# A change to a kernel

A Trainium2 kernel in raw Bass. Each change is traced through the code before it is run; then its result is given, and at the end why.

## The inputs

From the reference program:

~~~python
kernel_name = 'mk_gnn_resnorm_d2_gnn_r8_74b7f2'
~~~

The reference program's inputs, by name, type and shape:

~~~text
x: float32 [12500, 128]
src: int32 [400000]
dst: int32 [400000]
edge_attr_64: float32 [400000, 64]
L0_gnn_W1: float32 [128, 192]
L0_gnn_b1: float32 [128]
L0_gnn_W2: float32 [128, 128]
L0_gnn_b2: float32 [128]
L0_gnn_Wih: float32 [384, 128]
L0_gnn_bih: float32 [384]
L0_gnn_Whh: float32 [384, 128]
L0_gnn_bhh: float32 [384]
L1_gnn_weight: float32 [128, 128]
L1_gnn_root_weight: float32 [128, 128]
L1_gnn_bias: float32 [128]
~~~

## The kernel

This version passes the check below. Parts that the changes do not touch are left out, as marked.

~~~python
from contextlib import ExitStack
import concourse.bass as bass
from concourse import mybir
fp32 = mybir.dt.float32
fp16 = mybir.dt.float16
int32 = mybir.dt.int32
ALU = mybir.AluOpType
ACT = mybir.ActivationFunctionType
AX = mybir.AxisListType
NODES, EDGES, D, DE = 12500, 400000, 128, 64
P = 128
TILES = EDGES // P
BT = 5
BLOCKS = TILES // BT
BE = BT * P
# ... lines 16 to 36 left out
WB = 7
# ... lines 38 to 51 left out
GB = 10
PAIRS = GB // 2
PH = 32
PT = 5
PN = PT * P
# ... lines 57 to 72 left out
class Place:
# ... lines 74 to 76 left out
    def sb(self, name, shape, dt=fp32):
        return self.ctx.enter_context(self.nc.sbuf_tensor(self.prefix + name, shape, dt))
    def ps(self, name, cols=512):
        return self.ctx.enter_context(self.nc.psum_tensor(self.prefix + name, [P, cols], fp32))
    def sem(self, name):
        sem = self.ctx.enter_context(self.nc.semaphore(self.prefix + name))
        Place.taken.append(sem.num)
        return sem
    def sems(self, name, n):
        return [self.sem(f"{name}{k}") for k in range(n)]
class Shared:
    pass
def reach(eng, sem, value):
    if not isinstance(value, int) or value > 0:
        eng.wait_ge(sem, value)
class Step:
    def __init__(self, i, c, un=UN):
        self.i, self.c, self.un = i, c, un
    def times(self, n, plus=0):
        return self.i * (n * self.un) + (n * self.c + plus)
    def turn(self, ring, n, back=0):
        return self.i * (n * (self.un // ring)) + n * (self.c // ring + 1 - back)
# ... lines 99 to 110 left out
def prologue(nc, h):
# ... lines 112 to 123 left out
    with ExitStack() as ctx:
# ... lines 125 to 130 left out
        c1, lo = dst4[:].bitcast(fp32), src4[:].bitcast(fp32)
# ... lines 132 to 141 left out
        before, less, prev = m.sb("before", [C, LOS]), m.sb("less", [C, LOS]), m.sb("prev", [C, 1])
# ... lines 143 to 153 left out
        base, low = m.sb("base", [1, BLOCKS]), m.sb("low", [1, BLOCKS])
# ... lines 155 to 163 left out
        xt_in, src_in, dst_in = m.sems("xt_in", 2), m.sem("src_in"), m.sem("dst_in")
        samples_in, dst_col_in, w_in, kept_in, given = m.sem("samples_in"), m.sem("dst_col_in"), m.sem("w_in"), m.sem("kept_in"), m.sem("given")
        iotas, masks, w1b_zero = m.sem("iotas"), m.sem("masks"), m.sem("w1b_zero")
        y_ready, y_out, y_stored = m.sem("y_ready"), m.sem("y_out"), m.sems("y_stored", 2)
        hi_ready, c1_ready, lo_int, lo_ready = m.sem("hi_ready"), m.sem("c1_ready"), m.sem("lo_int"), m.sem("lo_ready")
        e_turned, e_out, e_stored, pad_ready = m.sem("e_turned"), m.sem("e_out"), m.sems("e_stored", 2), m.sem("pad_ready")
# ... lines 170 to 185 left out
        def _(sp):
# ... lines 187 to 206 left out
            for k in range(2):
                sp.dma_start(h.idx[k], h.src_idx[k * PH // 2:(k + 1) * PH // 2].rearrange("b p t -> p b t")).then_inc(h.idx_in[k], 16)
                sp.dma_start(h.ea[k][0:DE], h.ea_blocks[k:k + 1]).then_inc(h.ea_in[k], 16)
# ... lines 210 to 218 left out
        def _(act):
# ... lines 220 to 257 left out
            nc.scalar.copy(lo, src4[:]).then_inc(lo_ready, 1)
# ... lines 259 to 274 left out
        def _(pool):
# ... lines 276 to 308 left out
            for t in range(GT):
# ... lines 310 to 312 left out
                nc.gpsimd.indirect_dma_start(
                    out=wnd[t % 8][:].rearrange("p e s -> p (e s)"), out_offset=None, in_=h.E_wnd,
# ... lines 315 to 318 left out
            for c in range(4):
                for t in range(BT):
                    nc.gpsimd.indirect_dma_start(
                        out=h.yg[c][:, t, :], out_offset=None, in_=h.y,
                        in_offset=bass.IndirectOffsetOnAxis(ap=h.idx[0][:, c, t:t + 1], axis=0)).then_inc(h.gathered[c], 16)
            pool.wait_ge(cleared, 1)
        @block.vector
        def _(dve):
            V = nc.vector
            def edge_codes():
# ... lines 329 to 333 left out
                V.scalar_tensor_tensor(c1, dst4[:], float(C), hi4[:], ALU.mult, ALU.add).then_inc(c1_ready, 1)
            def sample_onehots():
# ... lines 336 to 343 left out
                for q in range(4):
                    part = slice(q * SQ, (q + 1) * SQ)
                    reach(dve, counted, q - 1)
# ... lines 347 to 353 left out
            def segment_keys():
                dve.wait_ge(dst_col_in, 32)
                V.tensor_tensor(h.seg_key[:].rearrange("p (b t) -> p b t", t=BT),
                                dcol[:].rearrange("p (b t) -> p b t", t=BT), wide(dbase[:], BT),
# ... lines 358 to 377 left out
            def running_sum():
# ... lines 379 to 382 left out
                V.tensor_tensor_scan(cum[:], hist2[:], zrow[:], 0.0, ALU.add, ALU.add).then_inc(scan, 1)
                dve.wait_ge(scan, 3)
                V.tensor_tensor(before[:], cum[:], hist2[:], ALU.subtract).then_inc(scan, 1)
            def first_edges():
# ... lines 387 to 389 left out
                V.tensor_scalar(less[:], before[:], prev[:, 0:1], -1.0, ALU.add, ALU.add).then_inc(scan, 1)
# ... lines 391 to 395 left out
            def keys(q):
# ... lines 397 to 399 left out
                reach(dve, key1_ready, q)
                V.scalar_tensor_tensor(far[:, 0:n], psc[q % 2][:, 0:n], float(-RW * 4 * P * q), iota98[:, 0:n],
                                       ALU.add, ALU.subtract).then_inc(key1_far, 1)
# ... lines 403 to 405 left out
                reach(dve, mask_used, q - 1)
# ... lines 407 to 409 left out
            def verdict():
# ... lines 411 to 416 left out
                V.tensor_reduce(rows[:], deg2[:].rearrange("p t e -> p (t e)"), AX.X, ALU.add).then_inc(picked, 1)
                dve.wait_ge(picked, 1)
                V.tensor_tensor(both[:], rows[:], h.caught[:], ALU.add).then_inc(picked, 1)
                dve.wait_ge(total, 1)
                V.tensor_tensor(okays[:], okays[:], psm[0:1, 448:449], ALU.add).then_inc(told, 1)
# ... lines 422 to 425 left out
            def folded_weights():
                dve.wait_ge(given, 80)
                V.tensor_copy(bsum[:, 0:D], bih[:, 0:D]).then_inc(sums, 1)
                V.tensor_tensor(bsum[:, D:3 * D], bih[:, D:3 * D], bhh[:, 0:2 * D], ALU.add).then_inc(sums, 1)
# ... lines 430 to 436 left out
                V.tensor_tensor(h.root1[:], h.root[:], h.ident[:], ALU.add).then_inc(kept, 1)
# ... lines 438 to 455 left out
        def _(pe):
            def y(k):
                pe.wait_ge(xt_in[k % 2], 16 * (k // 2 + 1))
                for n, (a, b) in enumerate(halves_of):
                    reach(pe, y_out, 2 * (k - 1) + n + 1)
# ... lines 461 to 464 left out
            def turn_codes(n):
                reach(pe, e_out, n - 1)
                for x, t in enumerate(pair_tiles(n)):
                    r = LASTQ if t == QS - 1 else P
                    for s, code in enumerate((c1, lo)):
# ... lines 470 to 489 left out
            def turn_windows(q):
                reach(pe, key1_far, q - 1)
                reach(pe, key2_ready, q - 1)
# ... lines 493 to 501 left out
                        last = nc.tensor.matmul(psh[:, 3 * t + k:3 * t + k + 1], mask[q % 2][:, k, x * P:(x + 1) * P],
                                                h.ones16[:, 0:1], start=True, stop=True)
                last.then_inc(mask_used, 1)
            pe.wait_ge(w_in, 16)
            y(0)
            pe.wait_ge(masks, 7)
            pe.wait_ge(c1_ready, 1)
            pe.wait_ge(lo_ready, 1)
            for k in range(1, NC):
                y(k)
                for n in pairs_at(k):
                    turn_codes(n)
                if 3 <= k <= 6:
                    count(k - 3)
                if k == 8:
                    halves()
                if k == 9:
                    rows_before()
                if k == 10:
                    turn_first()
            pe.wait_ge(given, 80)
            pe.wait_ge(y_out, 2 * NC)
            nc.tensor.matmul(psy[0][:, 0:3 * D], w2[:], wih[:], start=True, stop=True).then_inc(made, 1)
            nc.tensor.matmul(psy[1][0:1, 0:3 * D], b2[:], wih[:], start=True, stop=True).then_inc(made, 1)
            pe.wait_ge(e_out, EP)
            for q in range(QUADS):
                turn_windows(q)
                if q >= 1:
                    degrees(q - 1)
            degrees(QUADS - 1)
            pe.wait_ge(picked, 2)
            nc.tensor.matmul(psm[0:1, 448:449], both[:], h.ones[:, 0:1], start=True, stop=True).then_inc(total, 1)
class Phase:
    def __init__(self, i, p, tiles=PT, col=0):
# ... lines 536 to 541 stand in the diff
def units_of(k):
    first = sum(UNITS[x] for x in UNITS if x < k)
    return list(range(first, first + UNITS.get(k, 0)))
def strips_of(k):
    return [u // 2 for u in units_of(k) if u % 2 == 0]
def uses(x, n):
    return (n + AR - 1 - x) // AR
def block_loop(eng, body):
    for c in range(OPEN):
        body(Step(0, c))
    for c in range(OPEN, BLOCKS):
        p, k = divmod(c - OPEN, PH)
        body(Step(0, c), k, Phase(0, p))
def stream(nc, h):
    with ExitStack() as ctx:
# ... lines 557 to 563 stand in the diff
        row1 = [m.sb(f"row1{k}", [P, GB, RW], fp16) for k in range(2)]
        col1 = [m.sb(f"col1{k}", [P, GB, LOS], fp16) for k in range(2)]
# ... lines 566 to 576 stand in the diff
        inv = [m.sb(f"inv{k}", [P, 2]) for k in range(4)]
        mt, rr = [[yg[x][:, 2 * k:2 * k + 2, :] for k in range(2)] for x in range(2)]
        oo = [yg[2 + x][:, 2 * k:2 * k + 2, :] for x in range(2) for k in range(2)]
        out = [hid[x][:, 2 * k:2 * k + 2, :] for x in range(2) for k in range(2)]
        fst, fmv = m.sb("fst", [P, 2, 6]), [m.sb(f"fmv{k}", [P, 2, 2]) for k in range(2)]
        fstd, frstd, fmid = [[m.sb(f"{x}{k}", [P, 2]) for k in range(2)] for x in ("fstd", "frstd", "fmid")]
        tiny = m.sb("tiny", [P, 1])
        pse2 = m.ps("pse", 1024)
        pse = [pse2[:, 512 * k:512 * (k + 1)] for k in range(2)]
        psa = [m.ps(f"psa{k}") for k in range(3)]
        psw2, psw_third = m.ps("psw", 1024), m.ps("psw_third")
# ... lines 588 to 594 stand in the diff
        twin_ready, hot_ready, a_done, a_out = m.sem("twin_ready"), m.sem("hot_ready"), m.sem("a_done"), m.sem("a_out")
        ea_ready, cleared, rolled = m.sem("ea_ready"), m.sem("cleared"), m.sem("rolled")
        xt_in, deg_in, ones_set = m.sem("xt_in"), m.sem("deg_in"), m.sem("ones_set")
        xq_turned, xq_ready, g_done, rz_ready = m.sem("xq_turned"), m.sem("xq_ready"), m.sem("g_done"), m.sem("rz_ready")
        rh_done, t_ready, n_ready, mix = m.sem("rh_done"), m.sem("t_ready"), m.sem("n_ready"), m.sem("mix")
        v_done, stats, var_ready, std_ready = m.sem("v_done"), m.sem("stats"), m.sem("var_ready"), m.sem("std_ready")
        rstd_ready, xb_ready, hi_ready, z_ready = m.sem("rstd_ready"), m.sem("xb_ready"), m.sem("hi_ready"), m.sem("z_ready")
        x_turned, xtb_ready, r_done, r_ready = m.sem("x_turned"), m.sem("xtb_ready"), m.sem("r_done"), m.sem("r_ready")
        r_stored, strip_in, late_in = m.sem("r_stored"), m.sems("strip_in", RING), m.sems("late_in", RING)
        unit_done, unit_part, unit_added = m.sem("unit_done"), m.sem("unit_part"), m.sem("unit_added")
        r_in, inv_max, inv_ready, fmid_ready = m.sems("r_in", 2), m.sem("inv_max"), m.sem("inv_ready"), m.sem("fmid_ready")
        m_turned, mt_ready, prod_done, o_ready = m.sem("m_turned"), m.sem("mt_ready"), m.sem("prod_done"), m.sem("o_ready")
        fstats, fstd_ready, frstd_ready = m.sem("fstats"), m.sem("fstd_ready"), m.sem("frstd_ready")
        out_ready, out_stored = m.sem("out_ready"), m.sems("out_stored", 4)
        block = ctx.enter_context(nc.Block())
        LAST = [Phase(0, ITER), Phase(0, ITER + 1, 3, PN)]
        @block.sync
        def _(sp):
# ... lines 613 to 621 stand in the diff
                sp.wait_ge(g_done, ph.n(PT, 1))
                sp.dma_start(xt[:, 0:n], h.xT[:, bass.ds(ph.n(PN), n)]).then_inc(xt_in, 16)
                sp.dma_start(deg2[0:1, 0:n], h.deg[:, bass.ds(ph.n(PN), n)]).then_inc(deg_in, 16)
            def load_strip(ph, c, to, arrived):
                n, at = ph.tiles * (P // 2), ph.n(PN // 2)
                for e in range(2):
                    sp.dma_start(to[e::2, 0:ph.tiles, :],
                                 h.A[at // AG][e * C + c:e * C + c + 1, at % AG * LOS:(at % AG + n) * LOS].rearrange("a (t g l) -> (a g) t l", g=64, l=LOS)
                                 ).then_inc(arrived, 16)
            def store_r(ph):
                n = ph.tiles * P
                sp.wait_ge(r_ready, ph.n(1, 1))
                sp.dma_start(h.r[bass.ds(ph.n(PN), n), :].rearrange("(t p) f -> p t f", p=P), rb[:, 0:ph.tiles]).then_inc(r_stored, 16)
            def body(s, k=None, ph=None):
                if k == 0:
                    load_phase(ph)
                if s.c % (PH // 2) == 8 and s.c > PH // 2:
                    load_idx(s.back(-8), min(PH // 2, BLOCKS - s.c - 8))
                reach(sp, e_done, s.times(2, -2))
                if s.c >= 2:
                    sp.dma_start(ea[s.c % 2][0:DE], h.ea_blocks[bass.ds(s.times(1), 1)]).then_inc(ea_in[s.c % 2], 16)
                if k == 9:
                    for x in range(AR):
                        sp.wait_ge(a_stored[x], 16 * uses(x, PH * (ph.p + 1)))
                if k == 9 and ph.p == ITER:
                    load_phase(LAST[1])
                if k == 10 and ph.p == ITER:
                    sp.wait_ge(unit_done, ITER * TS + 1)
                    for c in range(RING - 1):
                        load_strip(ph, c, strip[c % RING], strip_in[c % RING])
                if k is not None and ph.p < ITER:
                    for c in strips_of(k + 1):
                        if c >= RING:
# ... lines 655 to 669 left out
                if c >= 2:
                    sp.wait_ge(o_ready, 2 * (c - 1))
                if c == (ITER + 1) * PN // LOS:
                    sp.wait_ge(r_stored, 16 * (ITER + 2) + 1)
                sp.dma_start(rr[c % 2], h.r[c * LOS:(c + 1) * LOS, :].rearrange("(e p) f -> p e f", e=2)).then_inc(r_in[c % 2], 16)
            def store_out(c):
                sp.wait_ge(out_ready, 2 * c + 2)
                sp.dma_start(h.out[c * LOS:(c + 1) * LOS, :].rearrange("(e p) f -> p e f", e=2), out[c % 4]
                             ).then_inc(out_stored[c % 4], 16)
            for c in range(RING - 1):
                load_late(c)
            sp.wait_ge(r_stored, 16 * (ITER + 1) + 1)
            for c in range(2):
                load_r(c)
            store_r(LAST[1])
            for c in range(C):
                if c + RING - 1 < C:
                    if c >= 1:
                        sp.wait_ge(unit_done, ITER * TS + 1 + 2 * c)
                    load_strip(LAST[0], c + RING - 1, strip[(c - 1) % RING], strip_in[(c - 1) % RING])
                    load_late(c + RING - 1)
                if c + 2 < C:
                    load_r(c + 2)
                if c >= 3:
                    store_out(c - 3)
            for c in range(C - 3, C):
                store_out(c)
            for x in range(4):
                sp.wait_ge(out_stored[x], 16 * ((C + 3 - x) // 4))
        @block.gpsimd
        def _(pool):
            def body(s, k=None, ph=None):
                if s.c < 4:
# ... lines 703 to 714 stand in the diff
            def store_a(s):
                act.wait_ge(a_out, s.times(PAIRS, PAIRS))
                at = s.c * GB
                act.dma_start(h.A[at // AG][:, at % AG * LOS:(at % AG + GB) * LOS],
# ... lines 719 to 725 stand in the diff
                    act.wait_ge(xq_turned, ph.n(1, 1))
                    for lo in range(0, T, 4):
                        hi = min(lo + 4, T)
                        last = nc.scalar.copy(xq[:, lo:hi, :], psw[lo // 4][:, 0:(hi - lo) * D].rearrange("p (t d) -> p t d", d=D))
                    last.then_inc(xq_ready, 1)
                if 3 <= k < 3 + T:
                    t = k - 3
                    act.wait_ge(g_done, ph.n(PT, t + 2))
                    nc.scalar.activation(rz[:, t, :], psw[(t + 2) % 3][:, D:3 * D], ACT.Sigmoid).then_inc(rz_ready, 1)
                if k == 8:
                    act.wait_ge(t_ready, ph.n(PT, T))
                    nc.scalar.activation(nn[:, 0:T], tt[:, 0:T], ACT.Tanh).then_inc(n_ready, 1)
                if k == 9:
                    act.wait_ge(var_ready, ph.n(1, 1))
                    nc.scalar.activation(std[:, 0:T], var[:, 0:T], ACT.Sqrt).then_inc(std_ready, 1)
                if k == 10:
                    act.wait_ge(xb_ready, ph.n(1, 1))
                    zz = z[1 if ph.col else 0]
                    if not ph.col:
                        act.wait_ge(unit_done, ph.n(TS, 1))
                    nc.scalar.activation(zz[:, 0:T, 0:D], xb[:, 0:T], ACT.Copy, scale=SCALE).then_inc(hi_ready, 1)
                if k == 11:
                    act.wait_ge(x_turned, ph.n(1, 1))
                    for lo in range(0, T, 4):
                        hi = min(lo + 4, T)
                        last = nc.scalar.copy(xtb[:, lo:hi, :], psw[lo // 4 + 1][:, 0:(hi - lo) * P].rearrange("p (t d) -> p t d", d=P))
                    last.then_inc(xtb_ready, 1)
            def body(s, k=None, ph=None):
                if s.c >= AR:
                    act.wait_ge(a_stored[s.c % AR], s.turn(AR, 16, 1))
                for j in range(PAIRS):
                    act.wait_ge(a_done, s.times(PAIRS, j + 1))
                    nc.scalar.copy(a_sb[s.c % AR][0:RW, j, :], psa[BANK[j]][0:RW, :]).then_inc(a_out, 1)
# ... lines 759 to 770 left out
            def keep_turned(c):
                act.wait_ge(m_turned, c + 1)
                reach(act, prod_done, c - 1)
                nc.scalar.copy(mt[c % 2], turn[c % 2][:, 0:2 * P].rearrange("p (e d) -> p e d", d=P)).then_inc(mt_ready, 1)
            def deviation(c):
                act.wait_ge(fstats, 4 * c + 4)
                nc.scalar.activation(fstd[c % 2][:], fmv[c % 2][:, :, 1], ACT.Sqrt, bias=tiny[:, 0:1]).then_inc(fstd_ready, 1)
            def norm(c):
                act.wait_ge(fmid_ready, c + 1)
                if c >= 4:
                    act.wait_ge(out_stored[c % 4], 16 * (c // 4))
                for e in range(2):
                    nc.scalar.activation(out[c % 4][:, e, :], oo[c % 4][:, e, :], ACT.Identity, bias=fmid[c % 2][:, e:e + 1],
                                         scale=frstd[c % 2][:, e:e + 1]).then_inc(out_ready, 1)
            for c in range(C + 3):
                if c < C:
                    keep_turned(c)
                if 2 <= c < C + 2:
                    deviation(c - 2)
                if c >= 3:
                    norm(c - 3)
            for x in range(AR):
                act.wait_ge(a_stored[x], 16 * uses(x, BLOCKS))
        @block.vector
        def _(dve):
            V = nc.vector
            regs = [dve.alloc_register(f"place{k}") for k in range(8)]
            seg_at = []
            def read_places(s, n):
                dve.load(regs[0:n], h.rel[0:1, bass.ds(s.times(1), n)])
                seg_at[:] = [dve.snap(r, min_val=0, max_val=ROOM) for r in regs[0:n]]
            def add_segment(s, at):
                dve.wait_ge(e_done, s.times(2, 4 if s.c < BLOCKS - 1 else 3))
                reach(dve, agg_done, s.times(1))
                V.tensor_tensor(acc[:, bass.ds(at, SEGW)], acc[:, bass.ds(at, SEGW)], pse[1][:, 2 * D:2 * D + SEGW],
                                ALU.add).then_inc(agg_done, 1)
            def add_gathered(s, half):
# ... lines 808 to 816 stand in the diff
                              ).then_inc(twin_ready, 1)
            def twin_of(s, kind, lo, hi, n):
                return twin[s.c % 2][:, kind, lo:hi, :].unsqueeze(2).broadcast_to([P, hi - lo, n // 2, 2])
            def paired(n, groups):
                return h.iota_lo[:, 0:n].rearrange("p (a b) -> p a b", b=2).unsqueeze(1).broadcast_to([P, groups, n // 2, 2])
            def rows(s):
                dve.wait_ge(twin_ready, s.times(1, 1))
                reach(dve, a_done, s.times(PAIRS, -PAIRS))
                V.tensor_tensor(row1[s.c % 2][:].rearrange("p g (a b) -> p g a b", b=2), paired(RW, GB),
                                twin_of(s, 0, 0, GB, RW), ALU.is_equal)
            def cols(s, half):
                lo, hi = ((0, 6), (6, GB))[half]
                V.tensor_tensor(col1[s.c % 2][:, lo:hi, :].rearrange("p g (a b) -> p g a b", b=2), paired(LOS, hi - lo),
                                twin_of(s, 1, lo, hi, LOS), ALU.is_equal).then_inc(hot_ready, 1)
            def segment_hot(s):
                reach(dve, e_done, s.times(2))
                V.tensor_tensor(seg1[s.c % 2][:], wide(h.seg_key[:, bass.ds(s.times(BT), BT)], SEGW),
                                tall(h.iota_lo[:, 0:SEGW], BT), ALU.is_equal).then_inc(seg1_ready, 1)
            def unit_first(ph, u):
                dve.wait_ge(unit_done, ph.n(TS, u + 2))
                V.tensor_tensor(sums[:, u, :], sums[:, u, :], psw[(u + 2) % 3][:, 0:P + 1], ALU.add).then_inc(unit_part, 1)
            def unit_second(ph, u):
                dve.wait_ge(unit_part, ph.n(TS, u + 1))
                V.tensor_tensor(sums[:, u, 0:P], sums[:, u, 0:P], psw[(u + 2) % 3][:, P + 1:XC], ALU.add).then_inc(unit_added, 1)
            def gate_work(k, ph):
                T = ph.tiles
                if 4 <= k < 4 + T:
                    t = k - 4
                    w = psw[(t + 2) % 3]
                    dve.wait_ge(rz_ready, ph.n(PT, t + 1))
                    V.tensor_tensor(tt[:, t, :], rz[:, t, 0:D], w[:, 3 * D:], ALU.mult).then_inc(rh_done, 1)
                    dve.wait_ge(rh_done, ph.n(PT, t + 1))
                    V.tensor_tensor(tt[:, t, :], tt[:, t, :], w[:, 0:D], ALU.add).then_inc(t_ready, 1)
                if k == 9:
                    dve.wait_ge(n_ready, ph.n(1, 1))
                    V.tensor_tensor(df[:, 0:T], xq[:, 0:T], nn[:, 0:T], ALU.subtract).then_inc(mix, 1)
                    dve.wait_ge(mix, ph.n(3, 1))
                    V.tensor_tensor(df[:, 0:T], df[:, 0:T], rz[:, 0:T, D:], ALU.mult).then_inc(mix, 1)
                    V.tensor_tensor(nn[:, 0:T], nn[:, 0:T], xq[:, 0:T], ALU.add).then_inc(mix, 1)
                    dve.wait_ge(mix, ph.n(3, 3))
                    V.tensor_tensor(vb[:, 0:T], df[:, 0:T], nn[:, 0:T], ALU.add).then_inc(v_done, 1)
# ... lines 858 to 860 left out
                    dve.wait_ge(stats, ph.n(2 * PT, T))
                    for t in range(T):
                        V.bn_aggr(mv[:, t, :], st[:, t, :]).then_inc(stats, 1)
                    dve.wait_ge(stats, ph.n(2 * PT, 2 * T))
                    V.tensor_scalar(var[:, 0:T], mv[:, 0:T, 1], EPS, None, ALU.add).then_inc(var_ready, 1)
                if k == 10:
# ... lines 867 to 870 left out
                    for t in range(T):
                        last = V.tensor_scalar(xb[:, t, :], vb[:, t, :], mv[:, t, 0:1], rstd[:, t:t + 1],
                                               ALU.subtract, ALU.mult)
                    last.then_inc(xb_ready, 1)
                if k == 11:
                    zz = z[1 if ph.col else 0]
                    dve.wait_ge(hi_ready, ph.n(1, 1))
                    V.scalar_tensor_tensor(zz[:, 0:T, D + 1:], xb[:, 0:T], SCALE, zz[:, 0:T, 0:D], ALU.mult,
                                           ALU.subtract).then_inc(z_ready, 1)
                if k == 12:
                    dve.wait_ge(r_done, ph.n(1, 1))
                    dve.wait_ge(r_stored, ph.n(16, 1))
                    for lo in range(0, T, 4):
                        hi = min(lo + 4, T)
                        last = V.tensor_tensor(rb[:, lo:hi, :], psw[lo // 4][:, 0:(hi - lo) * D].rearrange("p (t d) -> p t d", d=D),
                                               tall(h.bias_b[:], hi - lo), ALU.add)
                    last.then_inc(r_ready, 1)
            def roll(ph):
                dve.wait_ge(g_done, ph.n(PT, PT + 1))
# ... lines 890 to 949 left out
            for k in range(2):
                V.memset(ea[k][DE:P], 0.0).then_inc(ea_ready, 1)
            dve.wait_ge(ea_ready, 2)
            for k in range(2):
                V.memset(ea[k][DE:DE + 1], 1.0).then_inc(ea_ready, 1)
# ... lines 955 to 968 left out
            def add_high(c):
                dve.wait_ge(unit_done, ITER * TS + 2 * c + 3)
                V.tensor_tensor(sums[:, 2 * c:2 * c + 2, :], sums[:, 2 * c:2 * c + 2, :], pair[c % 2][:, :, 0:P + 1], ALU.add
                                ).then_inc(unit_part, 1)
            def add_low(c):
                dve.wait_ge(unit_part, ITER * TS + c + 1)
                V.tensor_tensor(sums[:, 2 * c:2 * c + 2, 0:P], sums[:, 2 * c:2 * c + 2, 0:P], pair[c % 2][:, :, P + 1:XC], ALU.add
# ... lines 976 to 981 left out
            def output(c):
# ... lines 983 to 985 left out
                reach(dve, out_ready, 2 * (c - 3))
                for e in range(2):
                    V.scalar_tensor_tensor(oo[c % 4][:, e, :], psa[c % 2][:, e * D:(e + 1) * D], inv[c % 4][:, e:e + 1], rr[c % 2][:, e, :],
                                           ALU.mult, ALU.add).then_inc(o_ready, 1)
# ... lines 990 to 996 left out
            def spread(c):
                dve.wait_ge(fstd_ready, c + 1)
                reach(dve, out_ready, 2 * (c - 1))
# ... lines 1000 to 1024 left out
        def _(pe):
            def segment(s):
                pe.wait_ge(relu_done, s.times(1, 1))
                pe.wait_ge(seg1_ready, s.times(1, 1))
                reach(pe, agg_done, s.times(1))
                pe.wait_ge(sum_done, s.times(2, 2))
                for t in range(BT):
                    last = nc.tensor.matmul(pse[1][:, 2 * D:2 * D + SEGW], hid[s.c % 2][:, t, :], seg1[s.c % 2][:, t, :],
                                            start=(t == 0), stop=(t == BT - 1))
                return last
            def edge_product(s, half):
                lo, hi = ((0, 3), (3, BT))[half]
                reach(pe, sum_done, s.times(2, half - 1))
                for t in range(lo, hi):
                    last = nc.tensor.matmul(pse[half][:, (t - lo) * D:(t - lo + 1) * D], ea[s.c % 2][:, t * P:(t + 1) * P],
                                            h.w1b[:], start=True, stop=True)
                last.then_inc(e_done, 1)
            def counts(s, j):
                if j in (0, 3):
                    pe.wait_ge(hot_ready, s.times(2, 1 if j == 0 else 2))
                reach(pe, a_out, s.times(PAIRS, SPENT[j]))
# ... lines 1046 to 1049 left out
            def unit(ph, u):
# ... lines 1051 to 1059 left out
                for t in range(PT):
                    last = nc.tensor.matmul(psw[(u + 2) % 3][:, 0:XC], strip[c % RING][:, t, u % 2 * P:(u % 2 + 1) * P],
                                            z[0][:, t, :], start=(t == 0), stop=(t == PT - 1))
                last.then_inc(unit_done, 1)
            def gate_work(k, ph):
                T = ph.tiles
# ... lines 1066 to 1074 left out
                if 3 <= k < 3 + T:
# ... lines 1076 to 1081 left out
                    if t >= 3:
                        pe.wait_ge(t_ready, ph.n(PT, t - 2))
# ... lines 1084 to 1087 left out
                if k == 10:
                    pe.wait_ge(xb_ready, ph.n(1, 1))
                    for t in range(T):
                        last = nc.tensor.transpose(psw[t // 4 + 1][:, t % 4 * P:(t % 4 + 1) * P], xb[:, t, :], h.ident[:])
                    last.then_inc(x_turned, 1)
                if k == 11:
                    pe.wait_ge(xtb_ready, ph.n(1, 2))
                    for t in range(T):
                        last = nc.tensor.matmul(psw[t // 4][:, t % 4 * D:(t % 4 + 1) * D], xtb[:, t, :], h.root1[:],
                                                start=True, stop=True)
                    last.then_inc(r_done, 1)
            def body(s, k=None, ph=None):
# ... lines 1100 to 1103 left out
                pe.wait_ge(ea_in[s.c % 2], s.turn(2, 16))
# ... lines 1105 to 1132 left out
            segment(Step(0, BLOCKS - 1)).then_inc(e_done, 1)
# ... lines 1134 to 1141 left out
            def last_unit(c):
# ... lines 1143 to 1150 left out
                for e in range(2):
                    for t in range(PT + 3):
                        a = strip[c % RING][:, t, e * P:(e + 1) * P] if t < PT else late[c % RING][:, t - PT, e * P:(e + 1) * P]
                        b = z[0][:, t, :] if t < PT else z[1][:, t - PT, :]
                        last = nc.tensor.matmul(pair[c % 2][:, e, 0:XC], a, b, start=(t == 0), stop=(t == PT + 2))
                    last.then_inc(unit_done, 1)
            def turn_sums(c):
                pe.wait_ge(unit_added, ITER * TS + c + 2)
                reach(pe, mt_ready, c - 1)
                for e in range(2):
                    last = nc.tensor.transpose(turn[c % 2][:, e * P:(e + 1) * P], sums[:, 2 * c + e, 0:P], h.ident[:])
                last.then_inc(m_turned, 1)
            def product(c):
                pe.wait_ge(mt_ready, c + 1)
                reach(pe, o_ready, 2 * (c - 1))
# ... lines 1166 to 1177 left out
def general(nc, h, layer):
    with ExitStack() as ctx:
# ... lines 1180 to 1182 left out
        idx, to = m.sb("idx", [P, BT], int32), m.sb("to", [P, BT], int32)
        ea = m.sb("ea", [P, BE])
        got, hid = m.sb("got", [P, BT, D]), m.sb("hid", [P, BT, D])
        key = [m.sb(f"key{k}", [P, BT]) for k in range(2)]
        hot = m.sb("hot", [P, BT, LO])
        mt = m.sb("mt", [P, LO])
        inv = m.sb("inv", [P, LO])
        pse = m.ps("pse", 1024)
        psf, psg = m.ps("psf"), m.ps("psg")
        loaded, gathered = m.sem("loaded"), m.sem("gathered")
        e_done, hid_ready, blocks_done = m.sem("e_done"), m.sem("hid_ready"), m.sem("blocks_done")
# ... lines 1194 to 1201 left out
        def _(sp):
            with unsorted(sp):
                with sp.Fori(0, BLOCKS) as b:
                    sp.wait_ge(blocks_done, b + 1)
                    sp.dma_start(idx[:], (h.dst_idx if layer else h.src_idx)[bass.ds(b, 1)]).then_inc(loaded, 16)
                    sp.dma_start(to[:], (h.src_idx if layer else h.dst_idx)[bass.ds(b, 1)]).then_inc(loaded, 16)
                    if layer == 0:
                        sp.dma_start(ea[0:DE], h.ea_blocks[bass.ds(b, 1)]).then_inc(loaded, 16)
# ... lines 1210 to 1216 left out
        def _(pool):
            with unsorted(pool):
                with pool.Fori(0, BLOCKS) as b:
                    pool.wait_ge(loaded, (b + 1) * (32 if layer else 48))
                    pool.sem_inc(own_step, 1)
                    for t in range(BT):
                        nc.gpsimd.indirect_dma_start(
                            out=got[:, t, :], out_offset=None, in_=h.x1 if layer else h.y,
                            in_offset=bass.IndirectOffsetOnAxis(ap=idx[:, t:t + 1], axis=0)).then_inc(gathered, 16)
        @block.scalar
        def _(act):
            with unsorted(act):
                with act.Fori(0, BLOCKS) as b:
                    act.wait_ge(e_done, b + 1) if layer == 0 else act.wait_ge(gathered, (b + 1) * (16 * BT))
                    nc.scalar.activation(hid[:], pse[:, 0:BE].rearrange("p (t d) -> p t d", d=D) if layer == 0
                                         else got[:], ACT.Copy if layer else ACT.Relu).then_inc(hid_ready, 1)
# ... lines 1233 to 1235 left out
        def _(dve):
            V = nc.vector
            with unsorted(dve):
                V.memset(h.agg[:], 0.0).then_inc(cleared, 1)
                V.memset(dsum[:], 0.0).then_inc(cleared, 1)
                if layer == 0:
                    V.memset(ea[DE:P], 0.0).then_inc(cleared, 1)
                    dve.wait_ge(cleared, 3)
                    V.memset(ea[DE:DE + 1], 1.0).then_inc(cleared, 1)
                dve.wait_ge(cleared, 2)
                dve.sem_inc(blocks_done, 1)
                with dve.Fori(0, BLOCKS) as b:
# ... lines 1248 to 1251 left out
                    with dve.Fori(0, CH // 2) as pair:
                        for k in range(2):
                            dve.wait_ge(key_ready, b * (CH + 1) + pair * 2 + (k + 1))
                            V.tensor_tensor(hot[:], wide(key[k][:], LO), tall(h.iota_lo[:], BT),
                                            ALU.is_equal).then_inc(hot_ready, 1)
                            V.tensor_scalar(key[1 - k][:], key[k][:], -float(LO), None,
                                            ALU.add).then_inc(key_ready, 1)
                            dve.wait_ge(summed, b * CH + pair * 2 + (k + 1))
                            at = bass.ds(pair * (2 * LO) + k * LO, LO)
                            V.tensor_tensor(h.agg[:, at], h.agg[:, at], psf[:, 0:LO], ALU.add).then_inc(added, 1)
                            V.tensor_tensor(dsum[:, at], dsum[:, at], psg[:, 0:LO], ALU.add).then_inc(added, 1)
# ... lines 1263 to 1272 left out
        def _(pe):
            with unsorted(pe):
                pe.wait_ge(cleared, 4 if layer == 0 else 2)
                with pe.Fori(0, BLOCKS) as b:
                    if layer == 0:
                        pe.wait_ge(loaded, (b + 1) * 48)
                        pe.wait_ge(gathered, (b + 1) * (16 * BT))
                        for t in range(BT):
                            nc.tensor.matmul(pse[:, t * D:(t + 1) * D], ea[:, t * P:(t + 1) * P], h.w1b[:],
                                             start=True, stop=False)
                            last = nc.tensor.matmul(pse[:, t * D:(t + 1) * D], h.ident[:], got[:, t, :],
                                                    start=False, stop=True)
                        last.then_inc(e_done, 1)
                    pe.wait_ge(hid_ready, b + 1)
                    pe.sem_inc(own_step, 1)
                    with pe.Fori(0, CH) as c:
                        pe.wait_ge(hot_ready, b * CH + c + 1)
                        for t in range(BT):
                            nc.tensor.matmul(psf[:, 0:LO], hid[:, t, :], hot[:, t, :], start=(t == 0),
                                             stop=(t == BT - 1))
                        for t in range(BT):
                            last = nc.tensor.matmul(psg[:, 0:LO], h.ones[:], hot[:, t, :], start=(t == 0),
                                                    stop=(t == BT - 1))
# ... lines 1296 to 1304 left out
def recover(nc, h):
    BC = WB * P
    with ExitStack() as ctx:
# ... lines 1308 to 1312 left out
        rz = [m.sb(f"rz{k}", [P, WB, 2 * D]) for k in range(2)]
        tt = [m.sb(f"tt{k}", [P, WB, D]) for k in range(2)]
        nn = [m.sb(f"nn{k}", [P, WB, D]) for k in range(2)]
# ... lines 1316 to 1320 left out
        xt_in, xq_in, deg_in = m.sems("gxt_in", 2), m.sems("gxq_in", 2), m.sems("deg_in", 2)
# ... lines 1322 to 1326 left out
        xb, xtb, rb, base = xq, ag, tt, nn
# ... lines 1328 to 1331 left out
        r_stored, x_stored, base_ready = m.sems("r_stored", 2), m.sems("x_stored", 2), m.sem("base_ready")
# ... lines 1333 to 1339 left out
        def _(sp):
            with unsorted(sp):
                def gate():
                    sp.wait_ge(ones_set, 2)
                    def body(s):
                        k = s.c % 2
                        reach(sp, t_ready, s.times(WB, -WB))
# ... lines 1347 to 1350 left out
                        reach(sp, v_done, s.times(1, -1))
                        sp.dma_start(xq[k][:], h.x_tiles[:, bass.ds(s.times(WB * D), WB * D)]).then_inc(xq_in[k], 16)
                    batch_loop(sp, body)
                def norm():
                    def store_r(s):
                        k = s.c % 2
                        sp.wait_ge(rb_ready, s.times(1, 1))
                        for d in range(GN):
                            sp.dma_start(h.r.rearrange("(g w d) f -> d g w f", w=W, d=GN)[d, :, bass.ds(s.times(WB), WB), :],
                                         rb[k][d * GR:(d + 1) * GR]).then_inc(r_stored[k], 16)
                    def body(s):
                        k = s.c % 2
                        sp.wait_ge(xb_ready, s.times(WB, WB))
                        for d in range(GN):
                            sp.dma_start(h.x1.rearrange("(g w d) f -> d g w f", w=W, d=GN)[d, :, bass.ds(s.times(WB), WB), :],
                                         xb[k][d * GR:(d + 1) * GR]).then_inc(x_stored[k], 16)
# ... lines 1367 to 1377 left out
        def _(pool):
            with unsorted(pool):
                def gate():
                    agg = h.agg[:].rearrange("f (g w d) -> f w d g", w=W, d=GN)
                    def body(s):
                        reach(pool, g_done, s.times(WB, -WB))
# ... lines 1384 to 1386 left out
                def norm():
                    def body(s):
                        k = s.c % 2
                        pool.wait_ge(xb_ready, s.times(WB, WB))
                        reach(pool, rb_ready, s.times(1, -1))
                        nc.gpsimd.tensor_tensor(base[k][:], xb[k][:], tall(h.bias_b[:], WB), ALU.add).then_inc(base_ready, 1)
# ... lines 1393 to 1397 left out
        def _(act):
            with unsorted(act):
                def gate():
# ... lines 1401 to 1403 left out
                    def body(s):
                        k = s.c % 2
                        reach(act, v_done, s.times(1, -1))
                        for w in range(WB):
                            act.wait_ge(g_done, s.times(WB, w + 1))
                            nc.scalar.activation(rz[k][:, w, :], psn[w][:, D:3 * D], ACT.Sigmoid).then_inc(rz_ready, 1)
# ... lines 1410 to 1412 left out
                        nc.scalar.activation(nn[k][:], tt[k][:], ACT.Tanh).then_inc(n_ready, 1)
# ... lines 1414 to 1416 left out
                def norm():
                    act.wait_ge(moments, 1)
                    nc.scalar.activation(std[:], var[:], ACT.Sqrt).then_inc(moments, 1)
                    def body(s):
# ... lines 1421 to 1423 left out
                        reach(act, r_done, s.times(1, -1))
                        nc.scalar.copy(xtb[k][:], pst[k][:, 0:WB * P].rearrange("f (w p) -> f w p", p=P)).then_inc(xtb_ready, 1)
# ... lines 1426 to 1430 left out
        def _(dve):
            with unsorted(dve):
                def gate():
                    V = nc.vector
                    def blend(s):
                        k = s.c % 2
                        dve.wait_ge(n_ready, s.times(1, 1))
                        dve.wait_ge(xq_in[k], s.turn(2, 16))
                        reach(dve, stats, s.times(2 * WB + 1))
                        V.tensor_tensor(df[:], xq[k][:], nn[k][:], ALU.subtract).then_inc(mix, 1)
                        dve.wait_ge(mix, s.times(3, 1))
                        V.tensor_tensor(df[:], df[:], rz[k][:, :, D:], ALU.mult).then_inc(mix, 1)
                        V.tensor_tensor(nn[k][:], nn[k][:], xq[k][:], ALU.add).then_inc(mix, 1)
                        dve.wait_ge(mix, s.times(3, 3))
                        reach(dve, v_kept, s.times(1, -1))
                        V.tensor_tensor(vb[k][:], df[:], nn[k][:], ALU.add).then_inc(v_done, 1)
# ... lines 1447 to 1456 left out
                    def body(s):
                        k = s.c % 2
                        def add_in(w):
                            dve.wait_ge(rh_done, s.times(WB, w + 1))
                            V.tensor_tensor(tt[k][:, w, :], tt[k][:, w, :], psn[w][:, 0:D], ALU.add).then_inc(t_ready, 1)
                        reach(dve, n_ready, s.times(1, -1))
                        for w in range(WB):
                            dve.wait_ge(rz_ready, s.times(WB, w + 1))
                            V.tensor_tensor(tt[k][:, w, :], rz[k][:, w, 0:D], psn[w][:, 3 * D:], ALU.mult).then_inc(rh_done, 1)
# ... lines 1466 to 1474 left out
                def norm():
                    V = nc.vector
                    V.tensor_scalar(var[:], h.mv[:, :, 1], EPS, None, ALU.add).then_inc(moments, 1)
# ... lines 1478 to 1480 left out
                    def second(s):
                        k = s.c % 2
                        dve.wait_ge(r_done, s.times(1, 1))
                        if s.c >= 2:
                            dve.wait_ge(r_stored[k], s.turn(2, 16 * GN, 1))
                        dve.wait_ge(base_ready, s.times(1, 1))
                        V.tensor_tensor(rb[k][:], psr[k][:, 0:WB * D].rearrange("p (w d) -> p w d", d=D), base[k][:],
                                        ALU.add).then_inc(rb_ready, 1)
                    def body(s):
                        k = s.c % 2
                        if s.c >= 2:
                            second(s.back(2))
                            dve.wait_ge(x_stored[k], s.turn(2, 16 * GN, 1))
                            dve.wait_ge(rb_ready, s.times(1, -1))
                        for w in range(WB):
                            one = bass.ds(s.times(WB, w), 1)
                            V.tensor_scalar(xb[k][:, w, :], h.v[:, one, :].rearrange("p a d -> p (a d)"),
# ... lines 1498 to 1505 left out
        def _(pe):
            with unsorted(pe):
                def gate():
                    def body(s):
                        k = s.c % 2
                        pe.wait_ge(xt_in[k], s.turn(2, 16))
                        pe.wait_ge(deg_in[k], s.turn(2, 16))
                        pe.wait_ge(ag_ready, s.times(1, 1))
                        for w in range(WB):
                            reach(pe, t_ready, s.times(WB, w + 1 - WB))
# ... lines 1516 to 1520 left out
                def norm():
                    def root(s):
                        k = s.c % 2
                        pe.wait_ge(xtb_ready, s.times(1, 1))
                        reach(pe, rb_ready, s.times(1, -1))
                        for w in range(WB):
                            last = nc.tensor.matmul(psr[k][:, w * D:(w + 1) * D], xtb[k][:, w, :], h.root[:],
                                                    start=True, stop=True)
                        last.then_inc(r_done, 1)
                    def body(s):
# ... lines 1531 to 1533 left out
                        reach(pe, xtb_ready, s.times(1, -1))
                        for w in range(WB):
                            pe.wait_ge(xb_ready, s.times(WB, w + 1))
                            last = nc.tensor.transpose(pst[k][:, w * P:(w + 1) * P], xb[k][:, w, :], h.ident[:])
# ... lines 1538 to 1543 left out
def finish_buffers(m):
# ... lines 1545 to 1553 left out
    f.r_in, f.stored = m.sems("r_in", 2), m.sems("stored", 2)
# ... lines 1555 to 1565 left out
def finish_loads(nc, sp, h, f, s):
    k = s.c % 2
    reach(sp, f.added, s.times(1, -1))
# ... lines 1569 to 1573 left out
def finish_product(nc, pe, h, f, s):
    k = s.c % 2
    pe.wait_ge(f.mean_ready, s.times(1, 1))
    reach(pe, f.added, s.times(1, -1))
# ... lines 1578 to 1584 left out
def finish_mean(nc, dve, h, f, s, sums, degs, scale):
    V = nc.vector
    k = s.c % 2
    reach(dve, f.product, s.times(1, -1))
# ... lines 1589 to 1593 left out
def finish_norm(nc, dve, h, f, s):
    V = nc.vector
    k = s.c % 2
    dve.wait_ge(f.product, s.times(1, 1))
    dve.wait_ge(f.r_in[k], s.turn(2, 16))
    V.tensor_tensor(f.o[k][:], f.ps[k][0:SM, :].rearrange("p (j d) -> p j d", d=D), f.r[k][:],
                    ALU.add).then_inc(f.added, 1)
    dve.wait_ge(f.added, s.times(1, 1))
    reach(dve, f.out_ready, s.times(SJ))
# ... lines 1603 to 1610 left out
    V.tensor_scalar(f.var[:], f.mv[:, :, 1], EPS, None, ALU.add).then_inc(f.var_ready, 1)
# ... lines 1612 to 1618 left out
def reach_stored(dve, f, s):
    if s.c >= 2:
        dve.wait_ge(f.stored[s.c % 2], s.turn(2, 16, 1))
# ... lines 1622 to 1630 left out
def finish_sync(nc, sp, h, f):
    def body(s, half):
# ... lines 1633 to 1637 left out
def finish_scalar(nc, act, h, f):
    chunk_loop(act, lambda s, half: finish_root(nc, act, h, f, s))
def finish_tensor(nc, pe, h, f):
    chunk_loop(pe, lambda s, half: finish_product(nc, pe, h, f, s))
def finish_vector(nc, dve, h, f, sums, degs, scale):
    def body(s, half):
# ... lines 1644 to 1646 left out
def build(nc, given):
    with ExitStack() as ctx:
# ... lines 1649 to 1678 left out
        h.wnd_in, h.gathered = m.sems("wnd_in", 8), m.sems("gathered", 4)
        h.idx_in, h.ea_in, h.deg_stored = m.sems("idx_in", 2), m.sems("ea_in", 2), m.sem("deg_stored")
        Place.taken.clear()
        with ExitStack() as keys:
# ... lines 1683 to 1688 left out
            h.yg = [h.ring[:, BE * x:BE * (x + 1)].rearrange("p (t d) -> p t d", d=D) for x in range(4)]
            h.ea = [h.ring[:, BE * (4 + x):BE * (5 + x)] for x in range(2)]
            h.idx = [h.ring[:, 6 * BE + PH // 2 * BT * x:6 * BE + PH // 2 * BT * (x + 1)].bitcast(int32).rearrange("p (b t) -> p b t", t=BT) for x in range(2)]
# ... lines 1692 to 1707 left out
def layouts(x, src, dst, edge_attr_64, L0_gnn_W1, L0_gnn_b1, L0_gnn_W2, L0_gnn_b2, L0_gnn_Wih, L0_gnn_bih, L0_gnn_Whh,
# ... lines 1709 to 1715 left out
    return dict(
# ... lines 1717 to 1719 left out
        src_idx=np.concatenate([src, np.zeros(BE, src.dtype)]).reshape(BLOCKS + 1, BT, P).transpose(0, 2, 1),
        dst_idx=dst.reshape(BLOCKS, BT, P).transpose(0, 2, 1),
# ... lines 1722 to 1738 left out
~~~

## The check

Each version is built for the chip and then run in the instruction-level simulator with its race detector on. The run must end, and the outputs must be finite and agree with the reference within bounds. A version can fail by a data race, a semaphore race, a deadlock, NaN or inf, wrong values, a read of memory that it has not written, or a refusal by the build. The simulator fills memory that was never written with NaN and refuses most reads of bytes that still belong to an earlier tile.

## Change 1, to the kernel above

~~~diff
--- before.py
+++ after.py
@@ -536,6 +536,7 @@
         self.i, self.p, self.tiles, self.col = i, p, tiles, col
     def n(self, per, plus=0):
         return self.i * per + (self.p * per + plus)
+YR = 5
 UNITS = {k: 5 for k in range(12, PH)}
 UNITS[PH - 1] = UNITS[PH - 11] = 4
 assert sum(UNITS.values()) == TS
@@ -557,7 +558,8 @@
         m = Place(nc, ctx, "stream")
         acc = m.sb("acc", [P, ACC])
         sums = m.sb("sums", [P, TS, P + 1])
-        idx, ea, yg = h.idx, h.ea, h.yg
+        idx, ea = h.idx, h.ea
+        yg = h.yg + [m.sb(f"yg{k}", [P, BT, D]) for k in range(4, YR)]
         hid = [m.sb(f"hid{k}", [P, BT, D]) for k in range(2)]
         seg1 = [m.sb(f"seg1{k}", [P, BT, SEGW]) for k in range(2)]
         twin = [m.sb(f"twin{k}", [P, 2, GB, 2], fp16) for k in range(2)]
@@ -566,11 +568,12 @@
         a_sb = [m.sb(f"a_sb{k}", [P, PAIRS, 2 * LOS], fp16) for k in range(AR)]
         xt, xq = m.sb("xt", [D, PN]), m.sb("xq", [P, PT, D])
         deg2 = m.sb("deg2", [2, PN])
-        rz, tt, nn = m.sb("rz", [P, PT, 2 * D]), m.sb("tt", [P, PT, D]), m.sb("nn", [P, PT, D])
+        rz, nn = m.sb("rz", [P, PT, 2 * D]), m.sb("nn", [P, PT, D])
         df, vb = m.sb("df", [P, PT, D]), m.sb("vb", [P, PT, D])
         st, mv = m.sb("st", [P, PT, 6]), m.sb("mv", [P, PT, 2])
         var, std, rstd = m.sb("var", [P, PT]), m.sb("std", [P, PT]), m.sb("rstd", [P, PT])
-        xb, xtb, rb = m.sb("xb", [P, PT, D]), m.sb("xtb", [D, PT, P]), m.sb("rb", [P, PT, D])
+        tt = xb = m.sb("xb", [P, PT, D])
+        xtb, rb = m.sb("xtb", [D, PT, P]), m.sb("rb", [P, PT, D])
         z = [m.sb("z0", [P, PT, XC], fp16), m.sb("z1", [P, 3, XC], fp16)]
         strip = [m.sb(f"strip{k}", [P, PT, LOS], fp16) for k in range(RING)]
         late = [col1[k // 3][:, k % 3 * 3:k % 3 * 3 + 3, :] for k in range(6)] + [a_sb[0][:, 0:3, 0:LOS]]
@@ -588,7 +591,7 @@
         psw = [psw2[:, 0:512], psw2[:, 512:1024], psw_third[:]]
         pair = [x[:].rearrange("p (e c) -> p e c", e=2) for x in (pse2, psw2)]
         turn = [psw[2], psa[2]]
-        gathered = h.gathered
+        gathered = h.gathered + m.sems("gathered_more", YR - 4)
         idx_in, ea_in, a_stored = h.idx_in, h.ea_in, m.sems("a_stored", AR)
         e_done, sum_done, relu_done = m.sem("e_done"), m.sem("sum_done"), m.sem("relu_done")
         seg1_ready, agg_done = m.sem("seg1_ready"), m.sem("agg_done")
@@ -613,9 +616,9 @@
             def load_idx(s, n):
                 k = s.c // (PH // 2) % 2
                 if s.c >= PH:
-                    for x in range(4):
+                    for x in range(YR):
                         b = s.back(PH // 2 + 1 + x)
-                        sp.wait_ge(gathered[b.c % 4], b.turn(4, 16 * BT))
+                        sp.wait_ge(gathered[b.c % YR], b.turn(YR, 16 * BT))
                 sp.dma_start(idx[k][:, 0:n, :], h.src_idx[bass.ds(s.times(1), n)].rearrange("b p t -> p b t")).then_inc(idx_in[k], 16)
             def load_phase(ph):
                 n = ph.tiles * P
@@ -703,12 +706,13 @@
                     return
                 if s.c % (PH // 2) == 0:
                     pool.wait_ge(idx_in[s.c // (PH // 2) % 2], s.turn(PH, 16))
-                reach(pool, relu_done, s.times(1, -3))
+                reach(pool, relu_done, s.times(1, 1 - YR))
+                reach(pool, e_done, s.times(2, -6))
                 for t in range(BT):
                     nc.gpsimd.indirect_dma_start(
-                        out=yg[s.c % 4][:, t, :], out_offset=None, in_=h.y,
+                        out=yg[s.c % YR][:, t, :], out_offset=None, in_=h.y,
                         in_offset=bass.IndirectOffsetOnAxis(ap=idx[s.c // (PH // 2) % 2][:, s.c % (PH // 2), t:t + 1], axis=0)
-                    ).then_inc(gathered[s.c % 4], 16)
+                    ).then_inc(gathered[s.c % YR], 16)
             block_loop(pool, body)
         @block.scalar
         def _(act):
@@ -719,7 +723,7 @@
                               a_sb[s.c % AR][0:RW].rearrange("p g l -> p (g l)")).then_inc(a_stored[s.c % AR], 16)
             def relu(s):
                 act.wait_ge(sum_done, s.times(2, 2))
-                nc.scalar.activation(hid[s.c % 2][:], yg[s.c % 4][:], ACT.Relu).then_inc(relu_done, 1)
+                nc.scalar.activation(hid[s.c % 2][:], yg[s.c % YR][:], ACT.Relu).then_inc(relu_done, 1)
             def gate_work(k, ph):
                 T = ph.tiles
                 if k == 3:
@@ -808,9 +812,9 @@
                 lo, hi = ((0, 3), (3, BT))[half]
                 dve.wait_ge(e_done, s.times(2, half + 1))
                 if half == 0:
-                    dve.wait_ge(gathered[s.c % 4], s.turn(4, 16 * BT))
-                V.tensor_tensor(yg[s.c % 4][:, lo:hi, :], pse[half][:, 0:(hi - lo) * D].rearrange("p (t d) -> p t d", d=D),
-                                yg[s.c % 4][:, lo:hi, :], ALU.add).then_inc(sum_done, 1)
+                    dve.wait_ge(gathered[s.c % YR], s.turn(YR, 16 * BT))
+                V.tensor_tensor(yg[s.c % YR][:, lo:hi, :], pse[half][:, 0:(hi - lo) * D].rearrange("p (t d) -> p t d", d=D),
+                                yg[s.c % YR][:, lo:hi, :], ALU.add).then_inc(sum_done, 1)
             def twins(s):
                 w = twin[s.c % 2]
                 V.tensor_copy(w[:], h.keys[:, :, bass.ds(s.times(GB), GB)].unsqueeze(3).broadcast_to([P, 2, GB, 2])
~~~

### Trace

1. The hunks, in order.
- `YR = 5` is added at module level.
- `yg` becomes `h.yg` (four slices of `h.ring`) plus one new buffer `yg4` of `[P, BT, D]` fp32.
- `tt` loses its own buffer: `tt = xb = m.sb("xb", [P, PT, D])`.
- `gathered` becomes the four of `h.gathered` plus one new semaphore.
- `load_idx` waits on the last five blocks instead of four, modulo `YR`.
- The Pool body waits for `relu_done` at c+1-5 and newly for `e_done` at 2c-6, and its gathers use slot c%5.
- `relu` and `add_gathered` index slot and semaphore modulo `YR`.

2. Space, names and operands. `yg4` takes 5·128·4 = 2560 bytes per partition, and the dropped `tt` gave back 2560, so the net change is zero. `yg4` and `gathered_more0` collide with no printed name. A `[P, D]` slice of `yg4` is an SBUF gather destination like a slice of the ring, and the views `yg4[:, lo:hi, :]` have the same shapes as before. `yg` now mixes views and a tensor, but every printed use indexes `yg[..][:, t, :]`, `[:]` or a slice, which both accept. One semaphore is added; the Trainium skill gives 256 per NeuronCore. The total in use cannot be formed from the printed lines, and the growth is one.

3. First trips of the gather ring. The prologue issues blocks 0 to 3 into `h.yg[c]` with `h.gathered[c]`, five DMAs of 16 each, so 80 per block. In the stream, `turn(5, 80)` for c = 0..3 is 80·(0+1) = 80, and slots c%5 = 0..3 are the same buffers. `if s.c < 4:` still ends in `return`, so Pool starts at block 4, slot 4. Does anyone fill `yg4` before it is read? Block 4 issues five gathers covering t = 0..4, with `gathered[4]` reaching 80; `add_gathered` for block 4 waits `gathered[4] >= 80`. Every byte is written first. Block 5 goes to slot 0 and its wait is 80·2 = 160: 80 from the prologue, 80 from block 5.

4. Slot reuse. Block c overwrites what block c-5 used. `reach(pool, relu_done, s.times(1, 1 - YR))` asks for c-4 increments, that is relus 0..c-5. For c = 5 it is 1 (relu of block 0); for c = 300 it is 296 (relu of 295); for c = 624 it is 620 (relu of 619, slot 4, as 624%5 = 4). The relu is the last reader, as it waits `sum_done` at 2c+2, after both DVE adds. This closes both the write-after-read and the write-after-write.

5. Can two blocks' increments on one `gathered` semaphore mix? The Trainium skill's DMA page warns that two DMAs in flight on one semaphore can satisfy a wait early. Here block c+5 is issued only after relu c, which follows DVE's wait for all 80 of block c. The five DMAs in one block do share the semaphore, but every wait asks for the full 80 of that block. No partial threshold exists.

6. The new `e_done` wait. 2c-6 means both half products of blocks 0..c-4. Does it make a cycle? Block 4 needs e_done 2, block 0's products, which need `ea` and no gather. Block 624 needs 1242, through block 620. The products of block c-4 wait for `sum_done` of block c-5, whose gather was issued earlier in Pool's order. The `ea` load of block c-4 waits only for earlier products. The extra increment, `segment(Step(0, BLOCKS - 1)).then_inc(e_done, 1)`, follows the final products on the same engine. `e_done` is incremented by PE alone in the printed lines, so the threshold is met by one set of increments, without a cycle.

7. The index ring. At SP step 24, `load_idx` is called with s.c = 32 and refills `idx[0]`, last used by blocks 0..15. Its loop takes b = 32-17-x = 15, 14, 13, 12, 11. These fall in slots 0, 4, 3, 2, 1, so every semaphore is covered: 15 waits for 80·4 = 320, 11 waits for 80·3 = 240. Earlier blocks of each slot are included by count. At SP step 40 (s.c = 48) the blocks are 31..27; at 616 (s.c = 624) they are 607..603, and n = min(16, 1) = 1. Could SP stall Pool for ever? Pool's blocks through 31 need no index loaded at step 24, and at step 616 blocks through 607 already have theirs. Closed. `idx_in` counts and their slots are untouched.

8. The tail aliases. `mt` uses `yg[0]`, `rr` uses `yg[1]`, and `oo` uses `yg[2]` and `yg[3]`. BLOCKS = 3125/5 = 625. In the old ring the last users of slots 0..3 were blocks 624, 621, 622, 623; in the new ring they are 620, 621, 622, 623, with 624 in the unaliased `yg4`. Does a tail write get nearer a live gather? Slots 1..3 have the same final block as before. `mt` is written by ACT, which issued relu 620 earlier, and `keep_turned` waits `m_turned`, which follows `unit_added` after the loop. For `rr`, the first `load_r` follows `r_stored >= 16*(ITER + 1) + 1`. The extra 1 and the lines producing it are left out, but the block it must cover, 621, did not move, and Pool's wait, which the ring only relaxes, did not reach the relu of 621 before either.

9. `tt` and `xb` in one buffer, inside a phase. DVE writes `tt` at k = 4..8 (T = 5). ACT's Tanh at k = 8 waits `t_ready` for all T and reads `tt[:, 0:T]`. DVE at k = 9 waits `n_ready` before `df`; only at k = 10 does it write `xb`. That wait places the `xb` write after the Tanh read. No printed later line reads `tt` in that phase.

10. The same buffer, across phases. `xb` is read by ACT at k = 10 (`hi_ready`), by PE's transposes at k = 10 (`x_turned`), and by DVE at k = 11. DVE waits `hi_ready` at k = 11. At k = 12 it waits `r_done`, whose matmuls wait `xtb_ready`, and ACT raised that only after `x_turned`. The next phase's `tt` write at k = 4 comes later in DVE's order than these waits, so the ACT and PE readers are finished; DVE's own read is followed by its `sum_done` increments, which PE waits for before raising the `e_done` that DVE waits for ahead of that write.

11. The final three-tile phase `LAST[1]` might start `tt` before phase ITER finishes with `xb`. Its call sites are in the left-out lines. The printed `tt` write waits `rz_ready`, which needs `g_done` from that phase's PE products. Those products use the `psw` banks that phase ITER occupies with its transposes at k = 10 and its root products at k = 11. The printed waits bind the order if the calls come in phase order; whether they do is left out, and no printed line shows an overlap.

12. Nothing found is a fault. The riskiest new access is `tt` over `xb`: the in-phase write is closed by `dve.wait_ge(n_ready, ph.n(1, 1))` and the next phase's, against the ACT and PE reads, by `dve.wait_ge(r_done, ph.n(1, 1))`. The ring of five is closed by `relu_done` at c-4. The remaining doubt is the unprinted placement of `LAST[1]`. The forecast is a pass.

Verdict before the run: it passes the check (chance of passing: 87 in 100).

### Result

The version passed the check. It also gave the right result on a Trainium2 chip.

## Why change 1 passed

A near version was refused by the build:

~~~text
AssertionError: ran out of SBUF while allocating tensor stream_strip6 (dt.float16[128, 5, 256]); need 2560B, have 2080B (base=227264, top=229344)
  line 1739, in kernel: build(nc, args)
  line 1697, in build: stream(nc, h)
  line 577, in stream: strip = [m.sb(f"strip{k}", [P, PT, LOS], fp16) for k in range(RING)]
  line 78, in sb: return self.ctx.enter_context(self.nc.sbuf_tensor(self.prefix + name, shape, dt))
~~~

From that version to this one:

~~~diff
--- before.py
+++ after.py
@@ -569,9 +569,10 @@
         xt, xq = m.sb("xt", [D, PN]), m.sb("xq", [P, PT, D])
         deg2 = m.sb("deg2", [2, PN])
-        rz, tt, nn = m.sb("rz", [P, PT, 2 * D]), m.sb("tt", [P, PT, D]), m.sb("nn", [P, PT, D])
+        rz, nn = m.sb("rz", [P, PT, 2 * D]), m.sb("nn", [P, PT, D])
         df, vb = m.sb("df", [P, PT, D]), m.sb("vb", [P, PT, D])
         st, mv = m.sb("st", [P, PT, 6]), m.sb("mv", [P, PT, 2])
         var, std, rstd = m.sb("var", [P, PT]), m.sb("std", [P, PT]), m.sb("rstd", [P, PT])
-        xb, xtb, rb = m.sb("xb", [P, PT, D]), m.sb("xtb", [D, PT, P]), m.sb("rb", [P, PT, D])
+        tt = xb = m.sb("xb", [P, PT, D])
+        xtb, rb = m.sb("xtb", [D, PT, P]), m.sb("rb", [P, PT, D])
         z = [m.sb("z0", [P, PT, XC], fp16), m.sb("z1", [P, 3, XC], fp16)]
         strip = [m.sb(f"strip{k}", [P, PT, LOS], fp16) for k in range(RING)]
~~~

The tightest place is SBUF space. The fifth gather slot, `m.sb(f"yg{k}", [P, BT, D])`, costs 5·128·4 = 2560 bytes per partition. The near version kept a separate `tt` and failed at `stream_strip6`: 2560 bytes needed, 2080 left, 480 short. `tt = xb = m.sb("xb", [P, PT, D])` returns exactly 2560, so 4640 are free there and 2080 remain after that strip. The capacity rule comes from the message.

The sharing holds because the lifetimes are disjoint. `tt` is written at k 4 to 8 and read by Tanh. DVE waits `n_ready` at k 9, before `xb` is written at k 10. The readers of `xb` finish before the next phase: DVE waits `hi_ready` for ACT, and `r_done`, which follows `xtb_ready` and `x_turned`, for PE, and its own read at k 11 is covered by its `e_done` waits, since PE waits for DVE's later `sum_done` increments first.

The ring holds by `reach(pool, relu_done, s.times(1, 1 - YR))`: block c overwrites a slot only after relu c-5. The separate `tt` and `xb` of the earlier kernel needed no ordering of one against the other. Whether the near version's ring alone would run correctly was not run.

The trace in hindsight. The forecast was right. Step 2 decided the space with its 2560 bytes added and 2560 given back; steps 4, 9 and 10 closed the ring and the alias. Step 6 is false at "waits only for earlier products": before an `ea` load, SP also stands behind `load_phase` (`g_done`) and `load_idx` (`gathered`). Its conclusion survives: step 7 tests the `gathered` wait, and the new `e_done` wait asks for no more than Pool's old `relu_done` wait implied. Step 8's "only relaxes" survives the added `e_done` wait: the old wait covered relu c-4, which already implied 2c-6. Steps 8, 10 and 11 rested on left-out lines for the extra `r_stored` increment, the extra `xtb_ready` increment that PE's `ph.n(1, 2)` counts, and the place of `LAST[1]`; the pass settles all three for the simulator, and the chip run gave the right result.

To carry over. When a deeper ring is paid for by sharing two buffers, add up the bytes gained and spent, then check the wait between the first buffer's last read and the second's first write, within a phase and into the next.
